# A change to a kernel

A Trainium2 kernel in Tile. Each change is traced through the code before it is run; then its result is given, and at the end why.

## The inputs

From the reference program:

~~~python
kernel_name = 'mk_adj_seq_d1_adj_256_870abe'
def setup_inputs(seed: int = 0):
    np.random.seed(seed)
    _w = jnp.asarray
    def _rec_inputs():
        import jax
        import jax.numpy as jnp
        _gk = jax.random.key(seed)
        x = -9.806e-05 + 1 * jax.random.normal(jax.random.fold_in(_gk, 1), (16, 1024, 256), jnp.float32)
        _a = jax.random.bernoulli(jax.random.fold_in(_gk, 2), 0.00390625, (1024, 1024))
        _a = jnp.logical_or(_a, jnp.swapaxes(_a, -1, -2))
        _a = jnp.logical_or(_a, jnp.eye(1024, dtype=bool))
        _af = _a.astype(jnp.float32)
        _af = _af * jax.random.uniform(jax.random.fold_in(_gk, 3), (1024, 1024), jnp.float32, 0.05, 0.189921)
        adj = _af
        return x, adj
    x, adj = _rec_inputs()
    def _L0_gnn_setup():
        import jax, jax.numpy as jnp
        import numpy as np
        B, C, D = (16, 128, 256)
        key = jax.random.key(seed)
        ks = jax.random.split(key, 12)
        s = 0.05
        return {'h_t': jax.random.normal(ks[0], (B, C, D), jnp.float32), 'A_a': jax.random.normal(ks[1], (C, C), jnp.float32) * s, 'A_m': jax.random.normal(ks[2], (C, C), jnp.float32) * s, 'W1': jax.random.normal(ks[3], (2 * D, D), jnp.float32) * s, 'b1': jax.random.normal(ks[4], (D,), jnp.float32) * s, 'W2': jax.random.normal(ks[5], (D, 1), jnp.float32) * s, 'b2': jax.random.normal(ks[6], (1,), jnp.float32) * s, 'Wa': jax.random.normal(ks[7], (D, D), jnp.float32) * s, 'ba': jax.random.normal(ks[8], (D,), jnp.float32) * s, 'Wm': jax.random.normal(ks[9], (D, D), jnp.float32) * s, 'bm': jax.random.normal(ks[10], (D,), jnp.float32) * s, 'beta1': jnp.float32(1.0), 'beta2': jnp.float32(1.0), 'beta3': jnp.float32(1.0)}
    _L0_gnn_all = _L0_gnn_setup()
    _L0_gnn_in = {k: v for k, v in _L0_gnn_all.items() if k in ('W1', 'b1', 'W2', 'b2', 'Wa', 'ba', 'Wm', 'bm', 'beta1', 'beta2', 'beta3', )}
    del _L0_gnn_all
    return {
        "x": x,
        "adj": adj,
        "L0_gnn_W1": _L0_gnn_in["W1"],
        "L0_gnn_b1": _L0_gnn_in["b1"],
        "L0_gnn_W2": _L0_gnn_in["W2"],
        "L0_gnn_b2": _L0_gnn_in["b2"],
        "L0_gnn_Wa": _L0_gnn_in["Wa"],
        "L0_gnn_ba": _L0_gnn_in["ba"],
        "L0_gnn_Wm": _L0_gnn_in["Wm"],
        "L0_gnn_bm": _L0_gnn_in["bm"],
        "L0_gnn_beta1": _L0_gnn_in["beta1"],
        "L0_gnn_beta2": _L0_gnn_in["beta2"],
        "L0_gnn_beta3": _L0_gnn_in["beta3"],
    }
~~~

## The kernel

This version passes the check below.

~~~python
from contextlib import ExitStack
import concourse.bass as bass
import concourse.tile as tile
from concourse import bass_isa, mybir
from concourse._compat import with_exitstack
FP = mybir.dt.float32
FR = mybir.dt.float32r
I32 = mybir.dt.int32
AF = mybir.ActivationFunctionType
ALU = mybir.AluOpType
AX = mybir.AxisListType
P = 128
@with_exitstack
def kernel_body(
    ctx: ExitStack,
    tc: tile.TileContext,
    x: bass.AP,
    xT: bass.AP,
    adj: bass.AP,
    adjT: bass.AP,
    W1: bass.AP,
    b1: bass.AP,
    W2: bass.AP,
    b2: bass.AP,
    Wa: bass.AP,
    ba: bass.AP,
    Wm: bass.AP,
    bm: bass.AP,
    beta1: bass.AP,
    beta2: bass.AP,
    beta3: bass.AP,
    out: bass.AP,
):
    nc = tc.nc
    B, N, D = x.shape
    NT = N // P
    DC = D // P
    GB = 4
    NG = B // GB
    GD = GB * D
    W = 64
    NW = P // W
    TW = 5
    E = TW * P
    S = 24
    U = W // 2
    Q = 4
    V = W // Q
    QUARTERS = [[0], [0, 1], [1, 2], [2, 3], [3]]
    RC = 5 + S
    BIG = float(N * N)
    assert D == 256 and DC == 2 and NW == 2 and S % 8 == 0 and TW == Q + 1
    const = ctx.enter_context(tc.tile_pool(name="const", bufs=1))
    dram = ctx.enter_context(tc.tile_pool(name="dram", bufs=1, space=bass.MemoryType.DRAM))
    table = [dram.tile([N, 2 * GD], FP, name=f"table{g}") for g in range(NG)]
    adj_flat = adjT.rearrange("v (u one) -> (v u) one", one=1)
    x_rows = x.rearrange("b n d -> n b d")
    xT_rows = xT.rearrange("b (c p) n -> p (b c) n", p=P)
    def load_rows(src, n, name, engine=nc.scalar):
        t = const.tile([P, n], FP, name=name)
        engine.dma_start(t, bass.AP(tensor=src.tensor, offset=src.offset, ap=[[0, P], [1, n]]))
        return t
    def load_weights(src, name, engine=nc.scalar):
        t = const.tile([P, DC, D], FP, name=name)
        engine.dma_start(t, src.rearrange("(c p) k -> p c k", p=P))
        return t
    w_u = load_weights(W1[0:D], "w_u")
    b1_b = load_rows(b1, D, "b1_b")
    w_v = load_weights(W1[D:2 * D], "w_v")
    w2_b = load_rows(W2, D, "w2_b")
    b2_b = load_rows(b2, 1, "b2_b")
    def fixed(shape, name, dt=FP):
        return const.tile(shape, dt, name=name)
    ones = fixed([P, 2], "ones")
    nc.vector.memset(ones[:, 0:1], 1.0)
    nc.vector.memset(ones[:, 1:2], -1.0)
    ukey = fixed([P, N], "ukey")
    nc.vector.tensor_tensor_scan(ukey, ones[:, 0:1].to_broadcast([P, N]), ones[:, 1:2].to_broadcast([P, N]),
                                 float(N + 1), ALU.mult, ALU.add)
    upto = fixed([P, E], "upto")
    nc.vector.tensor_scalar(upto, ukey[:, :E], -1.0, float(N), ALU.mult, ALU.add)
    rows32 = fixed([P, 32], "rows32")
    nc.vector.transpose(rows32, upto[:, :32])
    row = rows32[:, 0:1]
    for q in range(1, P // 32):
        sl = slice(32 * q, 32 * q + 32)
        nc.vector.tensor_scalar(row[sl], row[sl], float(32 * q), None, ALU.add)
    late = fixed([P, 1], "late")
    nc.vector.tensor_scalar(late, row, float(W), None, ALU.is_ge)
    soon = fixed([P, 1], "soon")
    nc.vector.tensor_scalar(soon, row, float(W), None, ALU.is_lt)
    MID = TW // 2
    inw = fixed([P, 1], "inw")
    nc.vector.scalar_tensor_tensor(inw, late, -float(W), row, ALU.mult, ALU.add)
    from_q = fixed([P, NW * Q + 1], "from_q")
    nc.vector.tensor_scalar(from_q, upto[:, :NW * Q + 1], float(V), row, ALU.mult, ALU.is_le)
    hv = fixed([P, NW, Q, 1], "hv")
    nc.vector.tensor_tensor(hv.rearrange("p w q one -> p (w q one)"), from_q[:, :-1], from_q[:, 1:], ALU.subtract)
    mine = fixed([P, Q], "mine")
    nc.vector.tensor_tensor(mine, hv[:, 0, :, 0], hv[:, 1, :, 0], ALU.add)
    upper = fixed([P, 1], "upper")
    nc.vector.tensor_scalar(upper, inw, float(U), None, ALU.is_ge)
    since = fixed([P, 1], "since")
    nc.vector.scalar_tensor_tensor(since, upper, 2.0, mine[:, 1:2], ALU.mult, ALU.add)
    nc.vector.tensor_tensor(since, since, mine[:, 3:4], ALU.add)
    nc.vector.tensor_scalar(since, since, float(P), None, ALU.mult)
    until = fixed([P, 1], "until")
    nc.vector.tensor_scalar(until, since, float(2 * P), None, ALU.add)
    base = fixed([P, 1], "base")
    nc.vector.tensor_scalar(base, upper, float(E), None, ALU.mult)
    low_ = fixed([P, 1], "low_")
    nc.vector.tensor_scalar(low_, mine[:, 1:2], float(P), None, ALU.mult)
    second_ = fixed([P, 1], "second_")
    nc.vector.tensor_scalar(second_, mine[:, 2:3], float(P), None, ALU.mult)
    high_ = fixed([P, 1], "high_")
    nc.vector.tensor_scalar(high_, second_, -1.0, float(E), ALU.mult, ALU.add)
    sums = fixed([P, 4, NW, Q, V], "sums")
    ahead = sums[:, 0].rearrange("p w q v -> p (w q) v")
    same = hv.rearrange("p w q one -> p (w q) one").to_broadcast([P, NW * Q, V])
    nc.vector.memset(sums[:, 1:], 0.0)
    nc.vector.tensor_scalar(ahead, upto[:, :P].rearrange("p (q v) -> p q v", v=V), row, None, ALU.is_gt)
    nc.vector.tensor_tensor(ahead, ahead, same, ALU.mult)
    def of(q, n=1):
        return hv[:, :, q:q + n, :].to_broadcast([P, NW, n, V])
    nc.vector.tensor_tensor(sums[:, 0, :, 2:, :], sums[:, 0, :, 2:, :], of(2, 2), ALU.subtract)
    nc.vector.tensor_copy(sums[:, 1, :, 1:2, :], of(0))
    nc.vector.tensor_scalar(sums[:, 1, :, 2:3, :], of(3), -1.0, None, ALU.mult)
    nc.vector.tensor_copy(sums[:, 2, :, 2:3, :], of(1))
    nc.vector.tensor_tensor(sums[:, 3, :, 2:3, :], of(0), of(1), ALU.add)
    slot_of = fixed([P, NW, TW], "slot_of")
    for w in range(NW):
        nc.vector.tensor_scalar(slot_of[:, w, :], upto[:, :TW], float(P), row, ALU.mult, ALU.add)
    ident = fixed([P, P], "ident")
    nc.vector.tensor_scalar(ident, upto[:, :P], row, None, ALU.is_equal)
    place = upto[:, :W].rearrange("p (q v) -> p q v", v=V)
    slot, nth = upto, upto[:, :S]
    unit = fixed([P, P], "unit", FR)
    nc.vector.tensor_scalar(unit, upto[:, :P], 0.0, None, ALU.is_ge)
    edge = fixed([P, 1], "edge")
    nc.vector.tensor_scalar(edge, inw, 0.0, None, ALU.is_equal)
    def spread(parts, v):
        nc.vector.tensor_copy(parts, v)
        nc.vector.tensor_tensor(parts[W:], v[W:], parts[W:].bitcast(FP), ALU.subtract)
        nc.vector.tensor_scalar(parts, parts.bitcast(FP), edge, None, ALU.mult)
    b1_p = fixed([P, D], "b1_p", FR)
    bias_p = fixed([P, D], "bias_p", FR)
    uidx = const.tile([P, NT * NW, TW], I32, name="uidx")
    vidx = const.tile([P, NT * NW, TW], I32, name="vidx")
    val = const.tile([P, NT * NW, TW], FP, name="val")
    onehot = const.tile([P, NT * NW, 2 * Q, V], mybir.dt.bfloat16, name="onehot")
    whose = const.tile([P, NT * NW, E], mybir.dt.uint8, name="whose")
    thr = const.tile([P, NT], FP, name="thr")
    rest = const.tile([P, NT], FP, name="rest")
    nc.gpsimd.memset(val, 0.0)
    turns = const.tile([P, NT + 1], I32, name="turns")
    main = ctx.enter_context(ExitStack())
    gat = main.enter_context(tc.tile_pool(name="gat", bufs=1))
    one = main.enter_context(tc.tile_pool(name="one", bufs=1))
    big = main.enter_context(tc.tile_pool(name="big", bufs=2))
    hts = main.enter_context(tc.tile_pool(name="hts", bufs=NT // 2 + 1))
    hta = main.enter_context(tc.tile_pool(name="hta", bufs=3))
    wk = main.enter_context(tc.tile_pool(name="wk", bufs=3))
    psc = main.enter_context(tc.tile_pool(name="psc", bufs=2, space=bass.MemoryType.PSUM))
    psa = main.enter_context(tc.tile_pool(name="psa", bufs=1, space=bass.MemoryType.PSUM))
    psm = main.enter_context(tc.tile_pool(name="psm", bufs=2, space=bass.MemoryType.PSUM))
    def small(name):
        return psm.tile([P, 512], FP, name="misc")
    def aside(vt):
        return psc.tile([P, GD], FP, name="pc") if vt < EARLY - 1 else small("pl")
    NF = 5
    EARLY = 4
    fetched = []
    for i in range(NF):
        fetched.append(gat.tile([P, 2 * GD], FP, name=f"fetched{i}"))
    def lists(vt):
        fine = vt >= EARLY
        key = fetched[vt + 1][:, :N] if vt < EARLY else big.tile([P, N], FP, name="key", bufs=1)
        (nc.sync if 2 <= vt < EARLY else nc.gpsimd).dma_start(key, adjT[vt * P:(vt + 1) * P, :])
        yield
        R = wk.tile([P, RC], FP, name="R", bufs=4)
        top = R[:, 5:5 + S]
        count = wk.tile([P, 1], FP, name="count", bufs=4)
        unread = one.tile([P, N], mybir.dt.uint8, name="unread")
        if fine:
            nc.vector.scalar_tensor_tensor(key[:, :N // 2], key[:, :N // 2], 0.0, ukey[:, :N // 2],
                                           ALU.not_equal, ALU.mult)
            yield
        rest_ = slice(N // 2 if fine else 0, N)
        nc.vector.scalar_tensor_tensor(key[:, rest_], key[:, rest_], 0.0, ukey[:, rest_], ALU.not_equal, ALU.mult)
        nc.scalar.activation(unread, key, AF.Sign, accum_out=count)
        yield
        cand = wk.tile([P, N // P, 8], FP, name="cand", bufs=2)
        for c in range(N // P):
            nc.vector.max(cand[:, c, :], key[:, c * P:(c + 1) * P])
            if fine and c == N // P // 2 - 1:
                yield
        yield
        cut = wk.tile([P, 1], FP, name="cut", bufs=2)
        nc.vector.tensor_reduce(cut, cand[:, :, 7], AX.X, ALU.max)
        keys = cand.rearrange("p c e -> p (c e)")
        nc.vector.scalar_tensor_tensor(keys, keys, cut, keys, ALU.is_ge, ALU.mult)
        for s in range(0, S, 8):
            nc.vector.max(top[:, s:s + 8], keys)
            if s + 8 < S:
                nc.vector.scalar_tensor_tensor(keys, keys, top[:, s + 7:s + 8], keys, ALU.is_lt, ALU.mult)
            if fine and s == 8:
                yield
        used = wk.tile([P, S], FP, name="used", bufs=4)
        nc.vector.tensor_scalar(used, top, 0.0, None, ALU.is_gt, ALU.add, accum_out=R[:, 0:1])
        nc.vector.tensor_scalar(R[:, 2:3], row, float(N), float(vt * P * N), ALU.mult, ALU.add)
        nc.vector.memset(R[:, 3:4], 1.0)
        nc.vector.tensor_copy(R[:, 4:5], inw)
        yield
        pw = aside(vt)
        for i in range(4):
            nc.tensor.matmul(pw[:, i:i + 1], sums[:, i].rearrange("p w q v -> p (w q v)"), R[:, 0:1],
                             start=True, stop=True)
        yield
        first = R[:, 1:2]
        from_ = wk.tile([P, 1], FP, name="from", bufs=4)
        nc.vector.tensor_scalar(from_, pw[:, 1:2], base, low_, ALU.add, ALU.max)
        nc.vector.scalar_tensor_tensor(first, from_, high_, pw[:, 0:1], ALU.min, ALU.add)
        nc.vector.tensor_scalar(from_, pw[:, 2:3], second_, since, ALU.add, ALU.max)
        nc.vector.tensor_tensor(from_, pw[:, 3:4], from_, ALU.max)
        held = wk.tile([P, 1], FP, name="held", bufs=4)
        nc.vector.tensor_scalar(held, first, -1.0, until, ALU.mult, ALU.add)
        nc.vector.tensor_scalar(held, held, 0.0, R[:, 0:1], ALU.max, ALU.min)
        nc.vector.scalar_tensor_tensor(held, first, from_, held, ALU.is_ge, ALU.mult)
        nc.vector.tensor_tensor(R[:, 0:1], held, first, ALU.add)
        nc.vector.tensor_tensor(rest[:, vt:vt + 1], count, held, ALU.subtract)
        yield
        mark = big.tile([P, E], FP, name="made", bufs=1)
        nc.vector.tensor_scalar(mark, slot, R[:, 0:1], None, ALU.is_lt)
        none = wk.tile([P, 1], FP, name="none", bufs=4)
        nc.vector.tensor_scalar(none, held, 0.0, float(N + 1), ALU.is_equal, ALU.mult)
        nc.vector.tensor_scalar(held, held, -1.0, None, ALU.add)
        nc.vector.scalar_tensor_tensor(mark, slot, first, mark, ALU.is_ge, ALU.mult)
        last = wk.tile([P, 1], FP, name="last", bufs=4)
        nc.vector.scalar_tensor_tensor(used, nth, held, top, ALU.is_equal, ALU.mult, accum_out=last)
        nc.vector.tensor_tensor(thr[:, vt:vt + 1], last, none, ALU.add)
        if fine:
            yield
        RR = wk.tile([P, NW, RC], FP, name="RR", bufs=2)
        few = wk.tile([P, E], mybir.dt.uint8, name="few", bufs=2)
        nc.scalar.copy(few, mark)
        for w, mine in enumerate((soon, late)):
            nc.vector.tensor_scalar(RR[:, w, :], R, mine, None, ALU.mult)
        yield
        for w in range(NW):
            for h in range(2):
                (nc.gpsimd if vt < EARLY else nc.scalar).dma_start(whose[h * W:(h + 1) * W, vt * NW + w, :], few[w * W:(w + 1) * W])
        pe = aside(vt)
        for j in range(TW):
            nc.tensor.matmul(pe[:, j * NW * RC:(j + 1) * NW * RC], mark[:, j * P:(j + 1) * P],
                             RR.rearrange("p w r -> p (w r)"), start=True, stop=True)
        M = NW * TW
        L = wk.tile([P, M, RC], FP, name="L", bufs=2)
        nc.scalar.copy(L.rearrange("p (w j) r -> p w j r", w=NW),
                       pe[:, :M * RC].rearrange("p (j w r) -> p w j r", w=NW, r=RC))
        yield
        s_of = wk.tile([P, M], FP, name="s_of", bufs=2)
        nc.vector.tensor_tensor(s_of, slot_of.rearrange("p w j -> p (w j)"), L[:, :, 1], ALU.subtract)
        eq = wk.tile([P, M, S], FP, name="eq", bufs=1)
        nc.vector.tensor_tensor(eq, nth.unsqueeze(1).to_broadcast([P, M, S]),
                                s_of.unsqueeze(2).to_broadcast([P, M, S]), ALU.is_equal)
        if fine:
            yield
        nc.vector.tensor_tensor(eq, eq, L[:, :, 5:], ALU.mult)
        k_of = wk.tile([P, M], FP, name="k_of", bufs=2)
        nc.vector.tensor_reduce(k_of, eq, AX.X, ALU.add)
        if fine:
            yield
        sl = slice(vt * NW, (vt + 1) * NW)
        nc.vector.tensor_scalar(uidx[:, sl].rearrange("p w j -> p (w j)"), k_of, -1.0, float(N), ALU.mult, ALU.add)
        nc.vector.tensor_tensor(k_of, L[:, :, 2], k_of, ALU.subtract)
        nc.vector.scalar_tensor_tensor(k_of, L[:, :, 3], -BIG, k_of, ALU.mult, ALU.add)
        nc.vector.tensor_scalar(vidx[:, sl].rearrange("p w j -> p (w j)"), k_of, BIG + N, None, ALU.add)
        wanted.extend((i, j) for i in range(vt * NW, (vt + 1) * NW) for j in range(TW))
        yield
        col = L.rearrange("p (w j) r -> p w j r", w=NW)
        for i in range(2):
            nc.vector.tensor_tensor(
                onehot[:, sl].rearrange("p w (q i) v -> p w q i v", i=2)[:, :, :, i, :],
                place.unsqueeze(1).to_broadcast([P, NW, Q, V]),
                col[:, :, i:i + Q, 4:5].to_broadcast([P, NW, Q, V]), ALU.is_equal)
    wanted = []
    def fetch_val(n):
        for i, j in wanted[:n]:
            nc.gpsimd.indirect_dma_start(
                out=val[:, i, j:j + 1], out_offset=None, in_=adj_flat,
                in_offset=bass.IndirectOffsetOnAxis(ap=vidx[:, i, j:j + 1], axis=0),
                bounds_check=N * N - 1, oob_is_err=False)
        del wanted[:n]
    longest = const.tile([P, NT], FP, name="longest")
    def count_rest():
        most = const.tile([P, 1], FP, name="most")
        nc.vector.tensor_reduce(most, longest, AX.X, ALU.max)
        nc.vector.tensor_copy(turns[:, :NT], longest)
        nc.vector.tensor_copy(turns[:, NT:], most)
    due = {}
    def after(step, f):
        due.setdefault(step, []).append(f)
    FIRST = 6
    order = [(g, vt) for some in (range(FIRST), range(FIRST, NT)) for g in range(2) for vt in some]
    again = [(g, vt) for g, vt in order if vt >= FIRST]
    order += [(g, vt) for g in range(2, NG) for vt in range(NT)]
    hTs, begun = {}, set()
    alone = [(NG - 1, vt) for vt in range(2, 5)]
    def load_hT(k, apart=False):
        g, nt = k
        blocks = [k]
        if k in begun or k in alone:
            t = hta.tile([P, GB, DC, P], FP, name="hT_")
        else:
            t = hts.tile([P, GB, DC, 2 * P], FP, name="hT")
            if nt + 1 < NT:
                blocks.append((g, nt + 1))
        n = P * len(blocks)
        for c in range(0, n, P) if apart else (0,):
            m = P if apart else n
            nc.sync.dma_start(t.rearrange("p b c n -> p (b c) n")[:, :, c:c + m],
                              xT_rows[:, g * GB * DC:(g + 1) * GB * DC, nt * P + c:nt * P + c + m])
        for i, k in enumerate(blocks):
            hTs[k] = t[:, :, :, i * P:(i + 1) * P]
            begun.add(k)
    def copy_h(k, engine=nc.scalar):
        g, nt = k
        engine.dma_start(table[g][nt * P:(nt + 1) * P, GD:].rearrange("n (b d) -> n b d", b=GB),
                            x_rows[nt * P:(nt + 1) * P, g * GB:(g + 1) * GB, :])
    def half_product(p, hT, wt, h, begun):
        for bb in range(2):
            for i in range(DC):
                nc.tensor.matmul(p[:, bb * D:(bb + 1) * D], hT[:, 2 * h + bb, i, :], wt[:, i, :],
                                 start=(i == 0 and not begun), stop=(i == DC - 1), skip_group_check=begun)
    def add_row(p, parts):
        nc.tensor.matmul(p, unit, parts.unsqueeze(1).to_broadcast([P, 2, D]),
                         start=True, stop=False, skip_group_check=True)
    def rows(k, tab=None):
        g, nt = k
        tab = big.tile([P, GD], FP, name="tab") if tab is None else tab
        for h in range(2):
            step = yield
            c = slice(2 * h * D, (2 * h + 2) * D)
            p = small("p")
            half_product(p, hTs[k], w_u, h, False)
            nc.scalar.copy(tab[:, c], p)
            if h == 1 and k in again:
                del hTs[k]
        after(step + 1, lambda: nc.sync.dma_start(table[g][nt * P:(nt + 1) * P, :GD], tab))
    cuts = {}
    def halves(k):
        X = cuts[k] = big.tile([P, NW, GD], FR, name="X")
        low = one.tile([P, GD], FP, name="low")
        for h in range(2):
            step = yield
            c = slice(2 * h * D, (2 * h + 2) * D)
            p = small("p")
            add_row(p, b1_p)
            half_product(p, hTs[order[k]], w_v, h, True)
            nc.scalar.copy(X[:, 0, c], p)
            nc.scalar.copy(low[:, c], p)
        after(step + (2 if k else 1), lambda: nc.vector.tensor_tensor(low, low, X[:, 0, :].bitcast(FP), ALU.subtract))
        yield
        nc.scalar.copy(X[W:, 1, :], X[W:, 0, :].bitcast(FP))
        for w in range(NW):
            yield
            nc.scalar.copy(X[(1 - w) * W:(2 - w) * W, w, :], low[w * W:(w + 1) * W])
    engines = mybir.EngineType
    main.enter_context(tc.manual_schedule(
        engines={engines.PE, engines.DVE, engines.Activation, engines.Pool, engines.SP}))
    def do(step):
        for f in due.pop(step, ()):
            f()
    def go(gen, step):
        try:
            gen.send(step)
        except StopIteration:
            pass
    T = TW * NW
    BS = NG * NT
    def where(n):
        k, s = divmod(n, T)
        w, j = divmod(s, TW)
        return k, *order[k], w, j
    def fetch(n):
        k, g, vt, w, j = where(n)
        nc.gpsimd.indirect_dma_start(
            out=fetched[n % NF], out_offset=None, in_=table[g],
            in_offset=bass.IndirectOffsetOnAxis(ap=uidx[:, vt * NW + w, j:j + 1], axis=0),
            bounds_check=N - 1, oob_is_err=False)
    made = [lists(vt) for vt in range(NT)]
    turn = [(g, vt) for g in range(2) for vt in (*range(FIRST, NT), *range(FIRST))]
    tabs = [fetched[0][:, :GD], *(f[:, GD:] for f in fetched)]
    for i in range(NT):
        if i < 2:
            next(made[i])
        if i % 2 == 0:
            load_hT(turn[i], i == 0)
        if i in (5, 7):
            next(made[i // 2])
    COPIES = 2
    for i in range(COPIES):
        copy_h(turn[i], nc.sync)
    script = ("r 0 0", "r r 0", "r 1", "0 r 1 1", "0 0 r r", "1 r 0 2 2", "r r 0 0 v 2", "1 1 r r",
              "2 r 1 r", "2 2 r r 1 1 h", "2 h 3 3", "2 2 h 3", "f h h 3", "3 3")
    m = 0
    piece = None
    parts = halves(0)
    for t, turns_ in enumerate(script):
        step = t - 100
        do(step)
        for c in turns_.split():
            if c == "r":
                if m % 2 == 0:
                    piece = rows(turn[m // 2], tabs[m // 2] if m // 2 < len(tabs) else None)
                    next(piece)
                go(piece, step)
                if m % 2 == 0 and m // 2 + COPIES < NT:
                    copy_h(turn[m // 2 + COPIES], nc.sync)
                m += 1
            elif c == "h":
                go(parts, step)
            elif c == "v":
                fetch_val(T)
                spread(b1_p, b1_b)
                next(parts)
            elif c == "f":
                for n in range(NF):
                    fetch(n)
            else:
                next(made[int(c)], None)
    do(len(script) - 100)
    def scale_late():
        nc.vector.tensor_scalar(ba_b, ba_b, be2, None, ALU.mult)
        nc.vector.scalar_tensor_tensor(bias, bias, be3, ba_b, ALU.mult, ALU.add)
        spread(bias_p, bias)
        nc.vector.tensor_scalar(w_a, w_a, be2, None, ALU.mult)
        nc.vector.tensor_scalar(w_m, w_m, be3, None, ALU.mult)
    marks, pcs, accs, evs, hbs, LTs, lefts = {}, {}, {}, {}, {}, {}, {}
    def load_mark(q):
        marks[q] = big.tile([P, E], FR, name="mark")
        nc.scalar.copy(marks[q], whose[:, order[q // NW][1] * NW + q % NW, :])
    def expand(n):
        k, g, vt, w, j = where(n)
        pcs[n] = psc.tile([P, GD], FP, name="pc")
        for h in range(2):
            c = slice(2 * h * D, (2 * h + 2) * D)
            nc.tensor.matmul(pcs[n][:, c], marks[n // TW][:, j * P:(j + 1) * P], cuts[k][:, w, c],
                             start=True, stop=True)
    def left_adj(n):
        k, g, vt, w, j = where(n)
        i = vt * NW + w
        m = len(QUARTERS[j])
        o = max(2 * j - 1, 0)
        lefts[n] = wk.tile([P, 2, GB, 2, V], FP, name="left")
        nc.scalar.activation(lefts[n][:, :m, :, 0, :], onehot[:, i, o:o + m, :].unsqueeze(2).to_broadcast([P, m, GB, V]),
                             AF.Copy, scale=val[:, i, j:j + 1])
    def gate(n):
        k, g, vt, w, j = where(n)
        t = one.tile([P, GB, D], FP, name="t")
        nc.vector.tensor_tensor(t, fetched[n % NF][:, :GD].rearrange("p (b d) -> p b d", b=GB),
                                pcs.pop(n).rearrange("p (b d) -> p b d", b=GB), ALU.add)
        sc = wk.tile([P, GB], FP, name="sc")
        for b in range(GB):
            nc.vector.scalar_tensor_tensor(t[:, b, :], t[:, b, :], 0.0, w2_b,
                                           ALU.max, ALU.mult, accum_out=sc[:, b:b + 1])
        gt = wk.tile([P, GB], FP, name="gt")
        nc.scalar.activation(gt, sc, AF.Sigmoid, bias=b2_b)
        for b in range(GB):
            m = len(QUARTERS[j])
            nc.scalar.activation(lefts[n][:, :m, b, 1, :], lefts[n][:, :m, b, 0, :], AF.Copy, scale=gt[:, b:b + 1])
    def aggregate(n):
        k, g, vt, w, j = where(n)
        left, f = lefts.pop(n), fetched[n % NF]
        for i, q in enumerate(QUARTERS[j]):
            h, r = divmod(q, 2)
            first = j == h * MID and r == 0
            if first:
                accs[h] = psa.tile([P, 2, D], FP, name=f"acc{h}")
            for b in range(GB):
                nc.tensor.matmul(accs[h][b * 2 * V:(b + 1) * 2 * V, r, :],
                                 left[:, i, b].rearrange("p k v -> p (k v)"), f[:, GD + b * D:GD + (b + 1) * D],
                                 start=first, stop=(j == q + 1), skip_group_check=True)
    def half_end(n, q):
        evs[q] = one.tile([P, 2, D], FP, name=f"ev{q}")
        nc.scalar.copy(evs[q], accs.pop(q))
    def turn_over(k, w, q, step):
        if w == 0 and q == 0:
            LTs[k] = one.tile([P, DC, GB, 2, P], FP, name="LT")
        LT = LTs[k]
        pt = small("pt")
        ev = evs.pop(q)
        for i in range(4):
            r, c = divmod(i, DC)
            nc.tensor.transpose(pt[:, i * P:(i + 1) * P], ev[:, r, c * P:(c + 1) * P], ident)
        v = slice(w * W + q * U, w * W + (q + 1) * U)
        r = (w * W + q * U) // V
        nc.scalar.copy(LT.rearrange("p c b k (r v) -> p r (c b k) v", v=V)[:, r:r + 2],
                       pt.rearrange("p (r i v) -> p r i v", r=2, v=V))
        apart = k == BS - 1 and w == NW - 1
        if not apart:
            if not q:
                return
            v = slice(w * W, (w + 1) * W)
        def times_h():
            m = LT[:, :, :, 0, v]
            nc.vector.tensor_tensor(m, m, hTs[order[k]].rearrange("p b c n -> p c b n")[:, :, :, v], ALU.mult)
            if w == NW - 1 and q == 1:
                del hTs[order[k]]
        after(step + (1 if k == BS - 1 else 2), times_h)
    def block_end(k):
        g, vt = order[k]
        hb = hbs[k]
        z = big.tile([P, GB, D], FP, name="z", bufs=1)
        for h in range(2):
            for i, wt in ((1, w_a), (0, w_m)):
                step = yield
                if i:
                    pz = small("pz")
                    add_row(pz, bias_p)
                for bb in range(2):
                    for c in range(DC):
                        nc.tensor.matmul(pz[:, bb * D:(bb + 1) * D], LTs[k][:, c, 2 * h + bb, i, :], wt[:, c, :],
                                         start=False, stop=(i == 0 and c == DC - 1), skip_group_check=True)
            sl = slice(2 * h, 2 * h + 2)
            nc.scalar.copy(z[:, sl], pz.rearrange("p (b d) -> p b d", b=2))
            after(step + 2, lambda sl=sl: nc.vector.scalar_tensor_tensor(z[:, sl], hb[:, sl], be1, z[:, sl],
                                                                         ALU.mult, ALU.add))
        after(step + 3, lambda: nc.sync.dma_start(
            out[g * GB:(g + 1) * GB, vt * P:(vt + 1) * P, :].rearrange("b p d -> p b d"), z))
        del hbs[k], LTs[k]
    tails = [(0, W, 0), (0, W, 1), (W, U, 2), (W + U, U, 3)]
    def tail_rows(t, v, m, f):
        g, vt = order[BS - 1]
        for i in range(P // m):
            b = g * GB + i + (f * P // m if m == W else 0)
            yield hbs[BS - 1][i * m:(i + 1) * m, f, :], t[b, vt * P + v:vt * P + v + m, :]
    def tail(parts, step):
        LT, hb = LTs[BS - 1], hbs[BS - 1]
        v, m, f = parts[0]
        c = P // m
        pz = small("pz")
        n = len(parts) * D
        nc.tensor.matmul(pz[:, :n], unit, bias_p.unsqueeze(1).to_broadcast([P, len(parts), D]),
                         start=True, stop=False, skip_group_check=True)
        for i, wt in enumerate((w_m, w_a)):
            for r in range(len(parts)):
                for d in range(DC):
                    for b in range(c):
                        bb = r * c + b
                        nc.tensor.matmul(pz[b * m:(b + 1) * m, r * D:(r + 1) * D], LT[:, d, bb, i, v:v + m],
                                         wt[:, d, :], start=False, stop=(i == 1 and d == DC - 1), skip_group_check=True)
            if i == 0:
                step = yield
        def add():
            z = hb[:, f:f + len(parts), :]
            nc.vector.scalar_tensor_tensor(z, z, be1, pz[:, :n].rearrange("p (r d) -> p r d", d=D), ALU.mult, ALU.add)
            for part in parts:
                for i, (z, o) in enumerate(tail_rows(out, *part)):
                    (nc.scalar if i % 2 else nc.sync).dma_start(o, z)
        after(step + 1, add)
    advance = {0: (3,), 2: (3,), 4: (3,)}
    for i, n in zip(range(EARLY, NT), (0, 19, 48, 88)):
        for o in (0, *range(4, 20)):
            advance[n + o] = (*advance.get(n + o, ()), i)
    loads, at = {}, {}
    def plan(blocks, ns):
        for k, (load, *pieces) in zip(blocks, ns):
            loads[load] = k
            at.update((n, k) for n in pieces)
    plan(turn[NT:], ((0, 8, 11), (5, 12, 15), (7, 18, 21), (12, 23, 25), (24, 32, 35), (31, 38, 41), (44, 51, 52),
                     (46, 53, 54)))
    plan([(2, vt) for vt in range(NT)], ((64, 72, 73), *((60 + 10 * i, 68 + 10 * i, 71 + 10 * i) for i in range(1, NT))))
    plan([(3, vt) for vt in range(NT)], ((131, 148, 151), (139, 158, 161), (158, 168, 171), (163, 178, 181),
                                         (170, 188, 191), (183, 194, 198), (188, 202, 208), (203, 214, 218)))
    plan(again, ((103,), (113,), (125,), (133,)))
    copied = set(turn[:NT])
    end = parts = piece = last = None
    load_mark(0)
    for n in range(2):
        expand(n)
    left_adj(0)
    total = BS * T
    for n in range(total + 2):
        k, s = divmod(n, T)
        if 1 <= n <= total:
            aggregate(n - 1)
            fetch_val(2)
            if n - 1 + NF < total:
                fetch(n - 1 + NF)
            if n % TW in (0, MID + 1):
                half_end(n - 1, 0 if n % TW else 1)
        if n < total:
            gate(n)
            if n + 1 < total:
                left_adj(n + 1)
        if n % TW == 1 and n // TW + 1 < total // TW:
            load_mark(n // TW + 1)
        do(n)
        if n + 2 < total:
            expand(n + 2)
        if n == 1:
            w_a = load_weights(Wa, "w_a", nc.sync)
            w_m = load_weights(Wm, "w_m", nc.sync)
            bias = load_rows(bm, D, "bias", nc.sync)
            ba_b = load_rows(ba, D, "ba_b", nc.sync)
            be1 = load_rows(beta1, 1, "be1", nc.sync)
            be2 = load_rows(beta2, 1, "be2", nc.sync)
            be3 = load_rows(beta3, 1, "be3", nc.sync)
            after(10, scale_late)
        if s == 0 and 0 < k < BS:
            hbs[k - 1] = big.tile([P, GB, D], FP, name="h_blk", bufs=1)
            g, vt = order[k - 1]
            nc.sync.dma_start(hbs[k - 1], x_rows[vt * P:(vt + 1) * P, g * GB:(g + 1) * GB, :])
        if n == total - 6:
            hbs[BS - 1] = hta.tile([P, GB, DC, P], FP, name="hT_").rearrange("p b c n -> p b (c n)")
            for v, m, f in tails:
                for h, o in tail_rows(x, v, m, f):
                    nc.sync.dma_start(h, o)
        for i in advance.get(n, ()):
            next(made[i], None)
        if (s == 1 and 0 < k < BS) or n == total:
            turn_over(k - 1, 1, 1, n)
        if s in (3, 4, 5, 6) and 0 < k < BS:
            if s == 3:
                end = block_end(k - 1)
                next(end)
            go(end, n)
        if s == 7 and k < BS:
            turn_over(k, 0, 0, n)
            turn_over(k, 0, 1, n)
        if s == 9 and k < BS:
            turn_over(k, 1, 0, n)
        if n == total - 2:
            end = tail(tails[:2], n)
            next(end)
        elif n == total - 1:
            go(end, n)
        elif n >= total:
            end = tail([tails[2 + n - total]], n)
            next(end)
            go(end, n)
            go(end, n)
        if k + 1 < BS and s in (0, 2, 3, 5, 6):
            if s == 0:
                parts = halves(k + 1)
                next(parts)
            go(parts, n)
        if n in loads:
            if loads[n] not in copied:
                copy_h(loads[n])
                copied.add(loads[n])
            if loads[n] not in hTs:
                load_hT(loads[n])
        if n in at:
            if at[n] != last:
                last = at[n]
                piece = rows(last)
                next(piece)
            go(piece, n)
        if n == 100:
            nc.gpsimd.partition_all_reduce(longest, rest, P, bass_isa.ReduceOp.max)
            after(n + 12, count_rest)
    do(total + 2)
    assert not due and not hTs and all(next(x, None) is None for x in made)
    main.close()
    any_left = nc.values_load(turns[0:1, NT:NT + 1], min_val=0, max_val=N,
                              skip_runtime_bounds_check_because="a count of at most N")
    with tc.If(any_left > 0):
        with ExitStack() as s2:
            fb = s2.enter_context(tc.tile_pool(name="fb", bufs=1))
            fw = s2.enter_context(tc.tile_pool(name="fw", bufs=2))
            fps = s2.enter_context(tc.tile_pool(name="fps", bufs=1, space=bass.MemoryType.PSUM))
            for vt in range(NT):
                hb = fb.tile([P, B, D], FP, name="fb_h")
                nc.sync.dma_start(hb, x_rows[vt * P:(vt + 1) * P, :, :])
                pvb = fb.tile([P, B, D], FP, name="fb_pv")
                for b in range(B):
                    hT = fw.tile([P, DC, P], FP, name="fb_hT")
                    nc.sync.dma_start(hT, xT_rows[:, b * DC:(b + 1) * DC, vt * P:(vt + 1) * P])
                    pp = fps.tile([P, D], FP, name="fb_pp")
                    for c in range(DC):
                        nc.tensor.matmul(pp, hT[:, c, :], w_v[:, c, :], start=(c == 0), stop=(c == DC - 1))
                    nc.vector.tensor_tensor(pvb[:, b, :], pp, b1_b, ALU.add)
                adj_b = fb.tile([P, N], FP, name="fb_adj")
                nc.sync.dma_start(adj_b, adjT[vt * P:(vt + 1) * P, :])
                key = fb.tile([P, N], FP, name="fb_key")
                nc.vector.scalar_tensor_tensor(key, adj_b, 0.0, ukey, ALU.not_equal, ALU.mult)
                nc.vector.scalar_tensor_tensor(key, key, thr[:, vt:vt + 1], key, ALU.is_lt, ALU.mult)
                am = fb.tile([P, 2, B, D], FP, name="fb_am")
                nc.vector.memset(am, 0.0)
                f = fb.tile([P, 2 * GD], FP, name="fb_f")
                nc.vector.memset(f, 0.0)
                n_turns = nc.values_load(turns[0:1, vt:vt + 1], min_val=0, max_val=N,
                                         skip_runtime_bounds_check_because="a count of at most N")
                with tc.For_i(0, n_turns, 1):
                    top = fw.tile([P, 8], FP, name="fb_top")
                    nc.vector.max(top, key)
                    idx = fw.tile([P, 1], I32, name="fb_idx")
                    nc.vector.tensor_scalar(idx, top[:, 0:1], -1.0, float(N), ALU.mult, ALU.add)
                    v1 = fw.tile([P, 1], FP, name="fb_val")
                    pick = fw.tile([P, N], FP, name="fb_pick", bufs=1)
                    nc.vector.scalar_tensor_tensor(pick, ukey, top[:, 0:1], adj_b, ALU.is_equal, ALU.mult,
                                                   accum_out=v1)
                    nc.vector.scalar_tensor_tensor(key, key, top[:, 0:1], key, ALU.is_lt, ALU.mult)
                    for g in range(NG):
                        nc.gpsimd.indirect_dma_start(
                            out=f, out_offset=None, in_=table[g],
                            in_offset=bass.IndirectOffsetOnAxis(ap=idx, axis=0),
                            bounds_check=N - 1, oob_is_err=False)
                        sc = fw.tile([P, GB], FP, name="fb_sc")
                        for b in range(GB):
                            hid = fw.tile([P, D], FP, name="fb_hid")
                            nc.vector.tensor_tensor(hid, f[:, b * D:(b + 1) * D], pvb[:, g * GB + b, :], ALU.add)
                            nc.vector.scalar_tensor_tensor(hid, hid, 0.0, w2_b, ALU.max, ALU.mult,
                                                           accum_out=sc[:, b:b + 1])
                        wt = fw.tile([P, GB], FP, name="fb_wt")
                        nc.scalar.activation(wt, sc, AF.Sigmoid, bias=b2_b)
                        nc.vector.tensor_scalar(wt, wt, v1, None, ALU.mult)
                        for b in range(GB):
                            hu = f[:, GD + b * D:GD + (b + 1) * D]
                            gb = g * GB + b
                            nc.vector.scalar_tensor_tensor(am[:, 0, gb, :], hu, v1, am[:, 0, gb, :],
                                                           ALU.mult, ALU.add)
                            nc.vector.scalar_tensor_tensor(am[:, 1, gb, :], hu, wt[:, b:b + 1], am[:, 1, gb, :],
                                                           ALU.mult, ALU.add)
                nc.vector.tensor_tensor(am[:, 0], am[:, 0], hb, ALU.mult)
                ob = out[:, vt * P:(vt + 1) * P, :].rearrange("b p d -> p b d")
                nc.sync.dma_start(hb, ob)
                for b in range(B):
                    pt = fps.tile([P, 2, DC, P], FP, name="fb_pt")
                    lt = fw.tile([P, 2, DC, P], FP, name="fb_lt")
                    for k in range(2):
                        for c in range(DC):
                            nc.tensor.transpose(pt[:, k, c, :], am[:, k, b, c * P:(c + 1) * P], ident)
                    nc.vector.tensor_copy(lt, pt)
                    pz = fps.tile([P, D], FP, name="fb_pz")
                    for k, w in enumerate((w_m, w_a)):
                        for c in range(DC):
                            nc.tensor.matmul(pz, lt[:, k, c, :], w[:, c, :],
                                             start=(k == 0 and c == 0), stop=(k == 1 and c == DC - 1))
                    nc.vector.tensor_tensor(hb[:, b, :], pz, hb[:, b, :], ALU.add)
                nc.sync.dma_start(ob, hb)
_W = ["W1", "b1", "W2", "b2", "Wa", "ba", "Wm", "bm", "beta1", "beta2", "beta3"]
_OUTS = [((16, 1024, 256), "float32")]
def kernel(**inputs):
    import numpy as _np
    import concourse.bacc as _bacc
    import concourse.tile as _tile
    from concourse import mybir as _mybir
    from concourse.bass_utils import run_bass_kernel_spmd as _run
    nc = _bacc.Bacc("TRN2", target_bir_lowering=False, num_devices=1)
    x, adj = _np.asarray(inputs["x"]), _np.asarray(inputs["adj"])
    laid = {"x": x, "xT": x.transpose(0, 2, 1), "adj": adj, "adjT": adj.T}
    for name in _W:
        a = _np.asarray(inputs["L0_gnn_" + name])
        laid[name] = a if name in ("W1", "Wa", "Wm") else a.reshape(-1)
    arrays, args = {}, []
    for name, a in laid.items():
        a = _np.ascontiguousarray(a)
        arrays[f"in_{name}_dram"] = a
        args.append(nc.dram_tensor(f"in_{name}_dram", a.shape, _mybir.dt.from_np(a.dtype), kind="ExternalInput").ap())
    for i, (shape, dtype) in enumerate(_OUTS):
        dt = _mybir.dt.from_np(_np.dtype(dtype))
        args.append(nc.dram_tensor(f"out_{i}_dram", shape, dt, kind="ExternalOutput").ap())
    with _tile.TileContext(nc) as tc:
        kernel_body(tc, *args)
    r = _run(nc, [arrays], core_ids=[0])
    return r.results[0]["out_0_dram"]
~~~

## The check

Each version is built for the chip and then run in the instruction-level simulator with its race detector on. The run must end, and the outputs must be finite and agree with the reference within bounds. A version can fail by a data race, a semaphore race, a deadlock, NaN or inf, wrong values, a read of memory that it has not written, or a refusal by the build. The simulator fills memory that was never written with NaN and refuses most reads of bytes that still belong to an earlier tile. Tile gives a tile its slot at its first write; tiles of one tag take their slots in the order in which the code first writes them, while other ready work may be reordered; a deadlock over slots is found when the kernel is built. The race detector takes semaphore waits and drains, with what follows from them, as order. Queue order serves between TensorE's matmuls and transposes, except in the row-tile case below; on another engine it does not order a compute instruction's write after an earlier compute instruction's read, whatever the distance. It also counts as data races, when nothing orders them, two engines on one PSUM bank and 32-partition quadrant, reads included; two matmuls from different row tiles of one tiling mode into one bank and quadrant; and two Pool instructions in which different Q7 cores both read or both write the same 16 partitions, the cores being counted from each operand's start partition. A wait on an engine's compute instruction covers its earlier compute instructions. Most reads of SBUF or PSUM bytes last written under another tensor's name are refused, padding included.

## Change 1, to the kernel above

~~~diff
--- before.py
+++ after.py
@@ -173,79 +173,95 @@
     for i in range(NF):
         fetched.append(gat.tile([P, 2 * GD], FP, name=f"fetched{i}"))
     def lists(vt):
-        fine = vt >= EARLY
         key = fetched[vt + 1][:, :N] if vt < EARLY else big.tile([P, N], FP, name="key", bufs=1)
         (nc.sync if 2 <= vt < EARLY else nc.gpsimd).dma_start(key, adjT[vt * P:(vt + 1) * P, :])
-        yield
+        yield "load"
         R = wk.tile([P, RC], FP, name="R", bufs=4)
         top = R[:, 5:5 + S]
         count = wk.tile([P, 1], FP, name="count", bufs=4)
         unread = one.tile([P, N], mybir.dt.uint8, name="unread")
-        if fine:
-            nc.vector.scalar_tensor_tensor(key[:, :N // 2], key[:, :N // 2], 0.0, ukey[:, :N // 2],
-                                           ALU.not_equal, ALU.mult)
-            yield
-        rest_ = slice(N // 2 if fine else 0, N)
-        nc.vector.scalar_tensor_tensor(key[:, rest_], key[:, rest_], 0.0, ukey[:, rest_], ALU.not_equal, ALU.mult)
+        for c in range(0, N, N if vt < EARLY else N // 2):
+            c = slice(c, c + (N if vt < EARLY else N // 2))
+            nc.vector.scalar_tensor_tensor(key[:, c], key[:, c], 0.0, ukey[:, c], ALU.not_equal, ALU.mult)
+            yield "op"
+        yield "slot"
         nc.scalar.activation(unread, key, AF.Sign, accum_out=count)
-        yield
+        yield "cut"
         cand = wk.tile([P, N // P, 8], FP, name="cand", bufs=2)
         for c in range(N // P):
             nc.vector.max(cand[:, c, :], key[:, c * P:(c + 1) * P])
-            if fine and c == N // P // 2 - 1:
-                yield
-        yield
+            if c < N // P - 1:
+                yield "op"
+        yield "cut"
         cut = wk.tile([P, 1], FP, name="cut", bufs=2)
         nc.vector.tensor_reduce(cut, cand[:, :, 7], AX.X, ALU.max)
+        yield "op"
         keys = cand.rearrange("p c e -> p (c e)")
         nc.vector.scalar_tensor_tensor(keys, keys, cut, keys, ALU.is_ge, ALU.mult)
+        yield "op"
         for s in range(0, S, 8):
             nc.vector.max(top[:, s:s + 8], keys)
+            yield "op"
             if s + 8 < S:
                 nc.vector.scalar_tensor_tensor(keys, keys, top[:, s + 7:s + 8], keys, ALU.is_lt, ALU.mult)
-            if fine and s == 8:
-                yield
+                yield "op"
         used = wk.tile([P, S], FP, name="used", bufs=4)
         nc.vector.tensor_scalar(used, top, 0.0, None, ALU.is_gt, ALU.add, accum_out=R[:, 0:1])
+        yield "op"
         nc.vector.tensor_scalar(R[:, 2:3], row, float(N), float(vt * P * N), ALU.mult, ALU.add)
+        yield "op"
         nc.vector.memset(R[:, 3:4], 1.0)
+        yield "op"
         nc.vector.tensor_copy(R[:, 4:5], inw)
-        yield
+        yield "step"
         pw = aside(vt)
         for i in range(4):
             nc.tensor.matmul(pw[:, i:i + 1], sums[:, i].rearrange("p w q v -> p (w q v)"), R[:, 0:1],
                              start=True, stop=True)
-        yield
+        yield "wait"
         first = R[:, 1:2]
         from_ = wk.tile([P, 1], FP, name="from", bufs=4)
         nc.vector.tensor_scalar(from_, pw[:, 1:2], base, low_, ALU.add, ALU.max)
+        yield "op"
         nc.vector.scalar_tensor_tensor(first, from_, high_, pw[:, 0:1], ALU.min, ALU.add)
+        yield "op"
         nc.vector.tensor_scalar(from_, pw[:, 2:3], second_, since, ALU.add, ALU.max)
+        yield "op"
         nc.vector.tensor_tensor(from_, pw[:, 3:4], from_, ALU.max)
+        yield "op"
         held = wk.tile([P, 1], FP, name="held", bufs=4)
         nc.vector.tensor_scalar(held, first, -1.0, until, ALU.mult, ALU.add)
+        yield "op"
         nc.vector.tensor_scalar(held, held, 0.0, R[:, 0:1], ALU.max, ALU.min)
+        yield "op"
         nc.vector.scalar_tensor_tensor(held, first, from_, held, ALU.is_ge, ALU.mult)
+        yield "op"
         nc.vector.tensor_tensor(R[:, 0:1], held, first, ALU.add)
+        yield "op"
         nc.vector.tensor_tensor(rest[:, vt:vt + 1], count, held, ALU.subtract)
-        yield
+        yield "cut"
         mark = big.tile([P, E], FP, name="made", bufs=1)
         nc.vector.tensor_scalar(mark, slot, R[:, 0:1], None, ALU.is_lt)
+        yield "op"
         none = wk.tile([P, 1], FP, name="none", bufs=4)
         nc.vector.tensor_scalar(none, held, 0.0, float(N + 1), ALU.is_equal, ALU.mult)
+        yield "op"
         nc.vector.tensor_scalar(held, held, -1.0, None, ALU.add)
+        yield "op"
         nc.vector.scalar_tensor_tensor(mark, slot, first, mark, ALU.is_ge, ALU.mult)
+        yield "op"
         last = wk.tile([P, 1], FP, name="last", bufs=4)
         nc.vector.scalar_tensor_tensor(used, nth, held, top, ALU.is_equal, ALU.mult, accum_out=last)
+        yield "op"
         nc.vector.tensor_tensor(thr[:, vt:vt + 1], last, none, ALU.add)
-        if fine:
-            yield
+        yield "op"
         RR = wk.tile([P, NW, RC], FP, name="RR", bufs=2)
         few = wk.tile([P, E], mybir.dt.uint8, name="few", bufs=2)
+        yield "slot"
         nc.scalar.copy(few, mark)
         for w, mine in enumerate((soon, late)):
             nc.vector.tensor_scalar(RR[:, w, :], R, mine, None, ALU.mult)
-        yield
+        yield "step"
         for w in range(NW):
             for h in range(2):
                 (nc.gpsimd if vt < EARLY else nc.scalar).dma_start(whose[h * W:(h + 1) * W, vt * NW + w, :], few[w * W:(w + 1) * W])
@@ -257,32 +273,38 @@
         L = wk.tile([P, M, RC], FP, name="L", bufs=2)
         nc.scalar.copy(L.rearrange("p (w j) r -> p w j r", w=NW),
                        pe[:, :M * RC].rearrange("p (j w r) -> p w j r", w=NW, r=RC))
-        yield
+        yield "wait"
         s_of = wk.tile([P, M], FP, name="s_of", bufs=2)
         nc.vector.tensor_tensor(s_of, slot_of.rearrange("p w j -> p (w j)"), L[:, :, 1], ALU.subtract)
+        yield "op"
         eq = wk.tile([P, M, S], FP, name="eq", bufs=1)
         nc.vector.tensor_tensor(eq, nth.unsqueeze(1).to_broadcast([P, M, S]),
                                 s_of.unsqueeze(2).to_broadcast([P, M, S]), ALU.is_equal)
-        if fine:
-            yield
+        yield "op"
         nc.vector.tensor_tensor(eq, eq, L[:, :, 5:], ALU.mult)
+        yield "op"
         k_of = wk.tile([P, M], FP, name="k_of", bufs=2)
         nc.vector.tensor_reduce(k_of, eq, AX.X, ALU.add)
-        if fine:
-            yield
+        yield "op"
         sl = slice(vt * NW, (vt + 1) * NW)
         nc.vector.tensor_scalar(uidx[:, sl].rearrange("p w j -> p (w j)"), k_of, -1.0, float(N), ALU.mult, ALU.add)
+        yield "op"
         nc.vector.tensor_tensor(k_of, L[:, :, 2], k_of, ALU.subtract)
+        yield "op"
         nc.vector.scalar_tensor_tensor(k_of, L[:, :, 3], -BIG, k_of, ALU.mult, ALU.add)
+        yield "op"
         nc.vector.tensor_scalar(vidx[:, sl].rearrange("p w j -> p (w j)"), k_of, BIG + N, None, ALU.add)
+        yield "op"
         wanted.extend((i, j) for i in range(vt * NW, (vt + 1) * NW) for j in range(TW))
-        yield
+        yield "cut"
         col = L.rearrange("p (w j) r -> p w j r", w=NW)
         for i in range(2):
             nc.vector.tensor_tensor(
                 onehot[:, sl].rearrange("p w (q i) v -> p w q i v", i=2)[:, :, :, i, :],
                 place.unsqueeze(1).to_broadcast([P, NW, Q, V]),
                 col[:, :, i:i + Q, 4:5].to_broadcast([P, NW, Q, V]), ALU.is_equal)
+            if i == 0:
+                yield "op"
     wanted = []
     def fetch_val(n):
         for i, j in wanted[:n]:
@@ -388,7 +410,9 @@
             out=fetched[n % NF], out_offset=None, in_=table[g],
             in_offset=bass.IndirectOffsetOnAxis(ap=uidx[:, vt * NW + w, j:j + 1], axis=0),
             bounds_check=N - 1, oob_is_err=False)
-    made = [lists(vt) for vt in range(NT)]
+    def whole(pieces):
+        return (said for said in pieces if said not in ("op", "slot"))
+    made = [whole(lists(vt)) if vt < EARLY else lists(vt) for vt in range(NT)]
     turn = [(g, vt) for g in range(2) for vt in (*range(FIRST, NT), *range(FIRST))]
     tabs = [fetched[0][:, :GD], *(f[:, GD:] for f in fetched)]
     for i in range(NT):
@@ -455,6 +479,18 @@
         lefts[n] = wk.tile([P, 2, GB, 2, V], FP, name="left")
         nc.scalar.activation(lefts[n][:, :m, :, 0, :], onehot[:, i, o:o + m, :].unsqueeze(2).to_broadcast([P, m, GB, V]),
                              AF.Copy, scale=val[:, i, j:j + 1])
+    running = []
+    def piece_of(r, n):
+        said = next(r[0], None)
+        if said is None:
+            running.remove(r)
+        else:
+            r[1:] = said not in ("slot", "step"), n + {"load": 4, "wait": 2, "slot": 1, "step": 1}.get(said, 0)
+    def fill(n, gap=True):
+        for r in running:
+            if r[1] == gap and r[2] <= n:
+                piece_of(r, n)
+                break
     def gate(n):
         k, g, vt, w, j = where(n)
         t = one.tile([P, GB, D], FP, name="t")
@@ -462,6 +498,7 @@
                                 pcs.pop(n).rearrange("p (b d) -> p b d", b=GB), ALU.add)
         sc = wk.tile([P, GB], FP, name="sc")
         for b in range(GB):
+            fill(n)
             nc.vector.scalar_tensor_tensor(t[:, b, :], t[:, b, :], 0.0, w2_b,
                                            ALU.max, ALU.mult, accum_out=sc[:, b:b + 1])
         gt = wk.tile([P, GB], FP, name="gt")
@@ -560,9 +597,7 @@
                     (nc.scalar if i % 2 else nc.sync).dma_start(o, z)
         after(step + 1, add)
     advance = {0: (3,), 2: (3,), 4: (3,)}
-    for i, n in zip(range(EARLY, NT), (0, 19, 48, 88)):
-        for o in (0, *range(4, 20)):
-            advance[n + o] = (*advance.get(n + o, ()), i)
+    start_list = dict(zip((0, 16, 48, 88), range(EARLY, NT)))
     loads, at = {}, {}
     def plan(blocks, ns):
         for k, (load, *pieces) in zip(blocks, ns):
@@ -619,6 +654,10 @@
                     nc.sync.dma_start(h, o)
         for i in advance.get(n, ()):
             next(made[i], None)
+        if n in start_list:
+            running.append([made[start_list[n]], True, n])
+            piece_of(running[-1], n)
+        fill(n, False)
         if (s == 1 and 0 < k < BS) or n == total:
             turn_over(k - 1, 1, 1, n)
         if s in (3, 4, 5, 6) and 0 < k < BS:
~~~

### Trace

**Step 1. The diff, hunk by hunk.**
- `lists`: `fine` goes. Yields now carry words: "load", "op", "slot", "cut", "step", "wait". Tiles `key`, `R`, `cand`, `made`, `RR`, `few`, `L`, `eq`, PSUM tag `misc`, and columns of `rest`, `thr`, `uidx`, `vidx`, `onehot`, `whose` are written at new places.
- `whole` filters out "op" and "slot" for vt < 4.
- `running`, `piece_of` and `fill` are new. `gate` calls `fill(n)` before each of its four VectorE instructions.
- `advance` loses lists 4 to 7. `start_list` is {0: 4, 16: 5, 48: 6, 88: 7}.
- The main loop starts a list and calls `fill(n, False)` once per trip.

**Step 2. Early lists and the final assert.** `all(next(x, None) is None for x in made)` was trivial while yields gave None; now a string would fail it. After `whole`, a list yields load, cut, cut, step, wait, cut, step, wait, cut: nine, as before, so ten `next` calls exhaust it. List 0: 1 + 9 from the script. List 1: 1 + 9. List 2: 1 + 9. List 3: 1 + 6 + 3 from `advance`. Each makes ten, so the assert holds for these and their instruction order is the former one.

**Step 3. Pace of a late list by hand (vt = 4, start n = 0).** At most four gap pieces and one non-gap piece run per trip.
- n=0: key DMA, "load", due at 4.
- n=4: two key halves, then the empty piece "slot", due at 5 outside a gap.
- n=5: Sign with `count`.
- n=6, 7: eight `max` pieces.
- n=8: reduce, threshold, max, mask. n=9: max, mask, max, `used`.
- n=10: R[:,2], R[:,3], R[:,4], then "step".
- n=11: `pw` matmuls, "wait", due at 13.
- n=13: `from_`, `first`, `from_`, `from_`.
- n=14: three `held` instructions and R[:,0].
- n=15: `rest[:, vt]`, mark, none, held.
- n=16: mark, last, thr, "slot". n=17: few, RR. n=18: whose DMAs, `pe`, L, "wait" until 20.
- n=20: s_of, eq, eq, k_of. n=21: uidx to vidx. n=22: `wanted`, both onehot writes, end.

So with no rival list, `rest[:, vt]` comes at start + 15 and the list ends at start + 22.

**Step 4. List 5 overlaps list 4.** It starts at n=16, due at 20. List 4 is first in `running` and takes all gaps of 20 and 21 and three of 22. List 5 gets the fourth at 22, its second half and "slot" at 23, Sign at 24, `pw` at 30, whose at 37, uidx at 40, onehot at 41. The `key` slot (bufs=1) was last read by list 4 at n=7; the `made` slot was last read at 18, and list 5 first writes it at 34. No slot cycle arises here.

**Step 5. Are the consumers of lists 4 and 5 late?** vt=4 is block k=4, n=40 to 49. `fetch(40)` is traced at n=36 and uidx stands at 21. `load_mark(8)` is at 36 and whose at 18. `left_adj(40)` is at 39, with onehot at 22 and val fetched at 23 to 27. For vt=5, `fetch(50)` and `load_mark(10)` are at 46, against 40 and 37; val is fetched at 42 to 46 and read first at 49. All in time.

**Step 6. Lists 6 and 7 and the gathers.** List 6: 48 to 70, first fetched for `order[12]` at n=116. List 7: 88 to 110, with `fetch(130)` at 126 and `left_adj(130)` at 129. In time for the gathers.

**Step 7. Does `pw` held over two trips lock the `misc` slots?** `pw` is written at trip m and read in gate(m+2). `block_end` may hold a `pz` in the other slot while a third `small` waits on TensorE. The release of `pw` needs VectorE up to gate(m+2), whose `expand(m+2)` is traced at trip m before `fill(n, False)`. `do(m+1)` holds only work from smalls of trip m-1 or earlier (`times_h` is after +2, `low` after +2, z after +2). `fetch(m+2)` was issued at m-2. Nothing VectorE needs lies behind the waiting matmul, so the queue moves on.

**Step 8. Other readers of list products: `rest` and `thr`.** `thr` is read only in the fallback after the loop. `rest` is read by

`if n == 100: nc.gpsimd.partition_all_reduce(longest, rest, P, bass_isa.ReduceOp.max)`

which takes all NT = 8 columns, and no hunk touches it. Formerly list 7 started at 88 with pieces at offsets 0, 4, 5, and so on. Its `rest` piece was the ninth (load, half, rest and Sign, cand half, cand, s==8, R, pw, rest), at offset 11, thus n=99, one trip before the reduction.

Now `start_list` still gives 88, and list 6 ended at 70, so list 7 runs alone. Load 88; key 92; Sign 93; max 94, 95; top 96, 97; R 98; `pw` 99; "wait" until 101; from_/first 101; held 102; `rest[:, 7:8]` in gate(103). At n=100 the generator stands in its wait.

**Step 9. Does anything else write column 7 of `rest`?** `rest = const.tile([P, NT], FP, name="rest")` has no memset; the only memset beside it is of `val`. The sole write is the subtract in `lists`. Columns 0 to 6 are written by n=63. So the Pool instruction, traced before the write at 103, has no producer for column 7: Tile sees the later subtract as a write after a read and orders it after the reduction. Those 4 bytes on each partition are unwritten on every schedule.

**Step 10. Correctness of the remaining pieces.** `unread`, `cand`, `eq` and `L` see no two lists at once in a clashing way. The split scratch updates keep their order on VectorE. `r[1:] = bool, int` keeps a three-element list, and `break` follows the removal. No earlier fault appears.

**Step 11. Weighing.** Slots and consumers of indices close. The certain fault is the reduction at n=100 reading `rest[:, 7]` three trips before its only write. It meets never-written memory; NaN in `longest` would only be a consequence, after the read itself. The forecast is a read of unwritten memory.

Verdict before the run: it reads memory that it has not written, or goes out of bounds (chance of passing: 3 in 100).

### Result

The version read memory that it had not written, or went out of bounds.

~~~text
RuntimeError: Attempt to read data for sbuf tensor rest_140 (id: 41) accessed memory that's partially uninitialized
~~~

## Trying a fix

Steps 8 and 9 found this fault: the message's `rest_140` is the tile `rest`, partially uninitialized in column 7, which list 7 writes in gate(103), while `if n == 100:` reduces all columns. The reduction must follow that write; moving it keeps the new pacing.

~~~diff
--- before.py
+++ after.py
@@ -698,5 +698,5 @@
                 next(piece)
             go(piece, n)
-        if n == 100:
+        if n == 104:
             nc.gpsimd.partition_all_reduce(longest, rest, P, bass_isa.ReduceOp.max)
             after(n + 12, count_rest)
~~~

At trip 104 the subtract into `rest[:, 7:8]` has been traced in gate(103), so the Pool reduction gets a wait on VectorE and every column is written. `count_rest` moves to 116, well before the loop ends, and `do` still pops it. No tile or slot is added. The remaining risk is a fault hidden behind the first one. Chance of passing: 90 in 100.

The patched version passed the check.

The run confirms that the reduction at `n == 104` finds every column of `rest` written; the patched version was not run on a chip. The patch cures the fault and keeps the whole re-pacing. It gives up four trips of earliness: `count_rest` moves from 112 to 116. Starting list 7 at 84 would be another mend, with its subtract in `gate(99)` by the same count, but no run tried it.

## Why change 1 failed

The deciding rule is that memory must be written before it is read, and it comes from the stated check. An instruction traced before the write has no producer to wait for, so more waits could not help; only a later reduction or an earlier subtract keeps the counts right, since a memset of column 7 would quiet the check and still leave out list 7's counts. Before the change these lines were protected by the pace alone: the subtract came at 88 + 11 = 99, one trip ahead.

On a chip (not run) column 7 of `rest`, and so of `longest`, would come from leftover bytes. These feed `turns`, hence `any_left` and `n_turns`, both loaded with the runtime bounds check skipped. By the code, a low value would drop edges of an overfull tile, and a wild one would set an arbitrary trip count, so harm is real.

The trace in hindsight. Step 8 decided it, by setting the reduction's trip against the new and the old write, and step 9 closed it. The recount agrees: three pieces at 92, four each at 94 to 97, three at 98, `pw` at 99, four each at 101 and 102, then the subtract. The ten calls per early list and the ends at 22, 41, 70 and 110 also hold.

Two side remarks are false, and neither touches the verdict. Step 1 gives `gate` four VectorE instructions, but it has five: `fill(n)` precedes the four of the loop and not the first `nc.vector.tensor_tensor`. Step 7 says that `do(m+1)` holds only work from smalls of trip m-1 or earlier, but `rows` queues its table write with `after(step + 1, ...)`, so at m = 11 the write of a trip-11 small stands in `do(12)`. That write is a DMA on `nc.sync`, not VectorE work.

Step 10 is thin, asserting without lines that `cand`, `eq` and `L` do not clash. The patched version keeps all this pacing and passed, which settles the doubts of steps 2, 4, 5, 6 and 7 for the simulator only. No step rested on left-out lines.

To carry over. When a change re-paces a generator whose consumer fires at a fixed trip such as `n == 100`, recount the trip of every write that this consumer reads, including side outputs such as `rest` and not only the main indices.
